# A change to a kernel

A Trainium2 kernel in raw Bass. Each change is traced through the code before it is run; then its result is given, and at the end why.

## The inputs

From the reference program:

~~~python
kernel_name = 'mk_flamingo_gated_d2_seqx_r4_41f237'
~~~

The reference program's inputs, by name, type and shape:

~~~text
x: float32 [2, 1024, 256]
ctx_1024: float32 [2, 77, 256]
fside_BxSxS2_0: float32 [2, 1024, 77]
g_xattn: float32 [2]
g_ffn: float32 [2]
L0_xattn_w_q: float32 [256, 256]
L0_xattn_w_k: float32 [256, 256]
L0_xattn_w_v: float32 [256, 256]
L0_xattn_w_o: float32 [256, 256]
L0_ffn_w1: float32 [1024, 256]
L0_ffn_w2: float32 [256, 1024]
L1_xattn_Wq: float32 [256, 256]
L1_xattn_bq: float32 [256]
L1_xattn_Wk: float32 [256, 256]
L1_xattn_bk: float32 [256]
L1_xattn_Wv: float32 [256, 256]
L1_xattn_bv: float32 [256]
L1_xattn_Wo: float32 [256, 256]
L1_xattn_bo: float32 [256]
L1_xattn_distance_scaling: float32 []
L1_ffn_router_w: float32 [8, 256]
L1_ffn_router_b: float32 [8]
L1_ffn_w1: float32 [8, 256, 1024]
L1_ffn_b1: float32 [8, 1024]
L1_ffn_w2: float32 [8, 1024, 256]
L1_ffn_b2: float32 [8, 256]
L1_ffn_gamma: float32 [256]
L1_ffn_beta: float32 [256]
~~~

## The kernel

This version passes the check below. Parts that the changes do not touch are left out, as marked.

~~~python
import numpy as np
from contextlib import ExitStack
import concourse.bass as bass
from concourse import mybir
F32, F16 = mybir.dt.float32, mybir.dt.float16
ALU = mybir.AluOpType
ACT = mybir.ActivationFunctionType
AX = mybir.AxisListType
B, S, D, H, KEYS, HID = 2, 1024, 256, 16, 77, 1024
HD = D // H
N = B * S
NT = N // 128
UR = 256
NU = N // UR
UPB = NU // B
DK = D // 128
FK = HID // 128
HH = H // 2
TPH = 5
KR = -(-HH * KEYS // TPH)
KC = KR * TPH
VW = HD + 1
VH0 = [t * KR // KEYS for t in range(TPH)]
VHN = [min(HH, ((t + 1) * KR - 1) // KEYS + 1) - VH0[t] for t in range(TPH)]
SLOTS = max(VHN)
SX = 16.0
SW = 16.0
SY = SX * SW
SK = 16.0
SSC = SY * SK / HD ** -0.5
SM = 1024.0
SV = 64.0
SONE = SV / SX
SHIFT = 8.0
MAGIC = 1.5 * 2.0 ** 23
EPS = 1e-5
def build(nc, io):
    es = ExitStack()
    with es:
        def sb(name, shape, dt=F32):
            return es.enter_context(nc.sbuf_tensor(name, shape, dt))
        def sem(name):
            return es.enter_context(nc.semaphore(name))
        id32 = sb("id32", [128, 128])
        id16 = sb("id16", [128, 128], F16)
# ... lines 46 to 54 left out
        wraw = {}
# ... lines 56 to 60 left out
        whl = {}
# ... lines 62 to 79 left out
        NSC = 5
# ... lines 81 to 99 left out
        xT = [sb(f"xT_{p}", [128, DK, N], F16) for p in ("hi", "lo")]
# ... lines 101 to 103 left out
        mT = sb("mT", [2 * H, 2, UR], F16)
# ... lines 105 to 110 left out
        xn = sb("xn", [128, 2, 2, D]); xnk = tw_raw[:, :, :].rearrange("p a (t d) -> p (a t) d", d=D)
        xq = sb("xq", [128, 2, 2, D], F16)
# ... lines 113 to 121 left out
        ps = [es.enter_context(nc.psum_tensor(f"ps{i}", [128, 512], F32)) for i in range(2)]
        psD2 = es.enter_context(nc.psum_tensor("psD", [128, 2, 512], F32))
        psBE = es.enter_context(nc.psum_tensor("psBE", [128, 2, 512], F32))
        psT = [es.enter_context(nc.psum_tensor(f"psT{i}", [128, 512], F32)) for i in range(2)]
        psQ, psG = ps
        psD = [psD2[:, i, :] for i in range(2)]
        def hps(n):
            return (psD2, psBE)[n % 2][:, :, :].rearrange("p b c -> p (b c)")
        def hTps(j):
            return (psT[0], psQ)[j][:, :].bitcast(F16)[:, 0:FK * 128].rearrange("p (c r) -> p c r", c=FK)
        def eps_(n):
            return (psD2[:, 0, :], psD2[:, 1, :], psBE[:, 0, :], psBE[:, 1, :])[n % 4]
# ... lines 134 to 151 left out
            def __init__(self, tag, names):
                self.s = {n: sem(f"{n}_{tag}") for n in names.split()}
            def __getitem__(self, n):
                return self.s[n]
        A = [Stage(f"a{l}", "pq pm pmT psc ppv poT pwo pxT qhi qlo mx ms mTc exp phi plo norm oTh oTl res app xn q1 xTh xTl")
             for l in (0, 1)]
        F = Stage("f0", "pm1 phT pm2 pxT gelu amax q1 hq hTc res xn xTh xTl")
        E = Stage("f1", "pm1 pm2 relu hhi hlo y var xgb out")
        L0 = Stage("l0", "xn pxT xTh xTl")
        C_ONES, C_ID, C_HMASK, C_SEL, C_VM, C_MIND, C_ID16, C_IDM, C_ALL = range(1, 10)
        def ge(eng, s, n):
            if n > 0:
                eng.wait_ge(s, n)
        def parts(tile, u):
            return [t[:, :, u * UR:(u + 1) * UR] for t in tile]
# ... lines 167 to 196 left out
        def _(pool):
            def link(i):
                n_pool[0] += 1
                i.then_inc(c_pool, 1)
                pool.wait_ge(c_pool, n_pool[0])
            def diag(t, v):
                link(nc.gpsimd.memset(t[:, :], 0.0))
                nc.gpsimd.affine_select(out=t[:, :], in_=t[:, :], compare_op=ALU.not_equal, fill=v, base=0,
                                        pattern=[[-1, 128]], channel_multiplier=1).then_inc(s_const, 1)
            def keys_low(l):
                pool.wait_ge(s_ks, l + 1)
                for c in range(DK):
                    for b in range(B):
                        i = nc.gpsimd.tensor_tensor(
                            kt[l][1][:, c, b, 0:HH * KEYS].rearrange("p (h k) -> p h k", h=HH),
                            ksp[1][:, c:c + 1, b * KEYS:(b + 1) * KEYS].to_broadcast([128, HH, KEYS]),
                            hmask[:, :].unsqueeze(2).to_broadcast([128, HH, KEYS]), ALU.mult)
                i.then_inc(s_ktl, 1)
            def rsqrt(n):
                pool.wait_ge(s_var, n + 1)
                nc.gpsimd.tensor_tensor(lns[:, n % 4, 1, :], lns[:, n % 4, 0, :], mhalf[:, :], ALU.pow).then_inc(s_rs, 1)
            nc.gpsimd.memset(epsc[:, 1:2], 1e-9)
            nc.gpsimd.memset(epsc[:, 3:4], MAGIC)
            def normalise(n, out, u, scale):
                rsqrt(n)
                g = lns[:, n % 4, :, :]
                pool.wait_ge(s_rs, n + 1)
                link(nc.gpsimd.tensor_tensor(g[:, 2, :], g[:, 1, :], g[:, 1, :], ALU.mult))
                link(nc.gpsimd.tensor_tensor(g[:, 3, :], g[:, 0, :], g[:, 2, :], ALU.mult))
                link(nc.gpsimd.tensor_scalar(g[:, 4, :], g[:, 3, :], -0.5 * scale, 1.5 * scale, ALU.mult, ALU.add))
                link(nc.gpsimd.tensor_tensor(g[:, 5, :], g[:, 4, :], g[:, 1, :], ALU.mult))
                link(nc.gpsimd.tensor_tensor(out, xs[:, 2 * u:2 * u + 2, :],
                                             mv[:, n % 4, :, 0:1].to_broadcast([128, 2, D]), ALU.subtract))
                return nc.gpsimd.tensor_tensor(out, out, g[:, 5, :].unsqueeze(2).to_broadcast([128, 2, D]), ALU.mult)
# ... lines 231 to 276 left out
            def plo_unit(l, u):
                a = A[l]
                for r in range(5):
                    n = 5 * u + r
                    pool.wait_ge(a["phi"], n + 1)
                    ge(pool, a["ppv"], 2 * (u - 1))
                    nc.gpsimd.tensor_tensor(pl[:, u % 2, 2 * r:2 * r + 2, :], p32[:, n % 4, :, :],
                                            ph[:, u % 2, 2 * r:2 * r + 2, :], ALU.subtract).then_inc(a["plo"], 1)
# ... lines 285 to 297 left out
            for u in range(NU):
                if u == 0:
                    pool.wait_ge(A[0]["xn"], 2 * NU)
                if u == 2:
                    pool.wait_ge(A[0]["psc"], 5 * NU)
                    keys_low(1)
                ge(pool, F["pxT"], u - 1)
                normalise(2 * NU + u, xn[:, u % 2, :, :], u, SX).then_inc(F["xn"], 1)
            pool.wait_ge(s_gsc, 3)
            pool.wait_ge(s_tw, 8)
            for s in range(NU + 3):
# ... lines 309 to 311 left out
                if 0 <= u < NU:
                    normalise(3 * NU + u, xnk[:, 2 * u:2 * u + 2, :], u, SX).then_inc(A[1]["xn"], 1)
            for u in range(NU):
                pool.wait_ge(A[1]["res"], u + 1)
# ... lines 316 to 321 left out
        def _(act):
# ... lines 323 to 334 left out
            def tables_kv(l):
# ... lines 336 to 345 left out
                ge(act, s_v, l)
                a_(v32[:, :, :], psD[1][0:KEYS, :].rearrange("p (b d) -> p b d", b=B), ACT.Copy, scale=SV).then_inc(s_v32, 1)
            def xT_hi(stage, u, bank=psT[1]):
                act.wait_ge(stage["pxT"], u + 1)
                a_(xT[0][:, :, u * UR:(u + 1) * UR], bank[:, :].rearrange("p (c r) -> p c r", c=DK),
                   ACT.Copy).then_inc(stage["xTh"], 1)
            act.wait_ge(s_const, C_ONES)
            a_(epsc[:, 0:1], epsc[:, 1:2], ACT.Copy)
            tables_kv(0)
            for u in (0, 1):
                w = "qo"[u]
                act.wait_ge(d_w[0, w], 16)
                a_(whl[0, w][0][:, :, :], wraw[0, w][:, :, :], ACT.Copy, scale=SW).then_inc(s_sph, 1)
                xT_hi(L0, u, psT[u])
            act.wait_ge(s_bc, 2)
            a_(gate[:, :], bc[:, 0:4], ACT.Tanh).then_inc(s_gate, 1)
            def setup(s, r):
                if s < 3 and r == (2 if s == 0 else 4):
                    xT_hi(L0, 2 * s + 2, psT[0])
                if s == 0 and r in (0, 2):
                    k = r // 2
                    raw, w, d = ((tw1_raw, tw1, d_tw1), (tw2_raw, tw2, d_tw2))[k]
                    act.wait_ge(d, 16)
                    a_(w[:, :, :], raw[:, :, :], ACT.Abs, accum_out=wsum[:, k:k + 1]).then_inc(s_abs, 1)
                if s in (3, 4) and r in (1, 2, 4, 5):
                    i = {1: 0, 2: 1, 4: 2, 5: 3}[r]
                    if s == 3 and i == 0:
                        act.wait_ge(s_ws, 1)
                        act.wait_ge(s_const, C_ALL)
                    k = s - 3
                    raw = tw_raw[:, k, i * 512:(i + 1) * 512]
                    a_(raw, raw, ACT.Identity, scale=wrs[:, k:k + 1], bias=epsc[:, 3:4]).then_inc(s_tr, 1)
                t = slice(r // 3 * NT // 2, (r // 3 + 1) * NT // 2)
                c = slice(r // 3 * N // 2, (r // 3 + 1) * N // 2)
                if s == 5 and r in (1, 4):
                    act.wait_ge(s_ln, 2)
                    act.wait_ge(s_gsc, 3)
                    a_(bN[:, t, :], distN[:, t, :], ACT.Copy, scale=dcol[:, 0:1])
                if s == 6 and r in (1, 4):
                    a_(bT[0][:, c], distT[:, c], ACT.Copy, scale=dcol[0:KEYS, 0:1]).then_inc(s_bt, 1)
                if s in (4, 5) and r == 3:
                    w = "qo"[s - 4]
                    act.wait_ge(d_w[1, w], 16)
                    a_(whl[1, w][0][:, :, :], wraw[1, w][:, :, :], ACT.Copy, scale=SW).then_inc(s_sph, 1)
            def expert_weights(s, r):
                raw, w, d = ((ew1_raw, ew1, d_ew1), (ew2_raw, ew2, d_ew2))[s - 2]
                if r == 1:
                    act.wait_ge(d, 16)
                n = w[0].shape[1] // 2
                i = r // 3
                a_(w[0][:, i * n:(i + 1) * n, :], raw[:, i * n:(i + 1) * n, :], ACT.Copy, scale=SW).then_inc(s_sph, 1)
            def attn_slot(l, s):
                a = A[l]
                u = s
                if u < NU:
                    act.wait_ge(a["pq"], u + 1)
                    ge(act, a["psc"], 5 * (u - 1))
                    for c in range(DK):
                        if l == 0:
                            i = a_(q[0][:, u % 2, c, :], psQ[:, c * UR:(c + 1) * UR], ACT.Copy)
                        else:
                            i = a_(q[0][:, u % 2, c, :], psQ[:, c * UR:(c + 1) * UR], ACT.Identity, bias=bqs[:, c:c + 1])
                    i.then_inc(a["qhi"], 1)
                u = s - 1
                if 0 <= u < NU:
                    act.wait_ge(a["pmT"], u + 1)
                    ge(act, a["psc"], 5 * (u - 1))
                    a_(mT[:, u % 2, :], psT[1][0:2 * H, 0:UR // 2].bitcast(F16), ACT.Copy).then_inc(a["mTc"], 1)
                u = s - 5
                if 0 <= u < NU:
                    if l == 0:
                        act.wait_ge(a["pxT"], u + 1)
                        a_(xT[0][:, :, u * UR:(u + 1) * UR],
                           psT[0][:, 0:256].bitcast(F16).rearrange("p (c r) -> p c r", c=DK),
                           ACT.Copy).then_inc(a["xTh"], 1)
                    else:
                        xT_hi(a, u, psT[0])
                for r in range(6):
                    if l == 0:
                        setup(s, r)
                    if l == 1 and s in (2, 3) and r in (1, 4):
                        expert_weights(s, r)
                    u = s - 1
                    n = 5 * u + r
                    if r < 5 and 0 <= u < NU:
                        act.wait_ge(a["psc"], n + 1)
                        ge(act, a["plo"], n - 3)
                        a_(p32[:, n % 4, :, :], psD[n % 2][0:KR, :].rearrange("p (t r) -> p t r", t=2),
                           ACT.Exp, scale=1.0 / SSC).then_inc(a["exp"], 1)
                    if r > 0 and 0 <= u < NU:
                        n -= 1
                        act.wait_ge(a["exp"], n + 1)
                        ge(act, a["ppv"], 2 * (u - 1))
                        a_(ph[:, u % 2, 2 * r - 2:2 * r, :], p32[:, n % 4, :, :], ACT.Copy).then_inc(a["phi"], 1)
                    u = s - 3
                    if r == 2 and 0 <= u < NU:
                        act.wait_ge(a["poT"], u + 1)
                        ge(act, a["pwo"], u - 1)
                        a_(oT[0][:, u % 2, :, :], psT[0][:, :].rearrange("p (c r) -> p c r", c=DK),
                           ACT.Copy).then_inc(a["oTh"], 1)
                    u = s - 4
                    if r == 5 and l == 0 and 0 <= u < NU:
                        act.wait_ge(a["xn"], 2 * u + 1)
                        for j in (0, 1):
                            i = a_(xn[:, u % 2, j, :], xn[:, u % 2, j, :], ACT.Identity, scale=am[:, 2, j:j + 1],
                                   bias=epsc[:, 3:4])
                        i.then_inc(a["q1"], 1)
            def ternary_first(s):
                f = F
                u = s
                if u < NU:
                    for j in (0, 1):
                        n = 2 * u + j
                        act.wait_ge(f["pm1"], n + 1)
                        if u > 0:
                            act.wait_ge(f["amax"], u)
                            act.wait_ge(f["q1"], 2 * u)
                        a_(h32[:, j, :], hps(n), ACT.Gelu, scale=dq1[:, n:n + 1]).then_inc(f["gelu"], 1)
                u = s - 1
                if 0 <= u < NU:
                    for j in (0, 1):
                        act.wait_ge(f["phT"], 2 * u + j + 1)
                        ge(act, f["pm2"], u - 1)
                        a_(hqT[:, u % 2, j, :, :], hTps(j), ACT.Copy).then_inc(f["hTc"], 1)
            def ternary_second(s):
                f = F
                u = s
                if u < NU:
                    for j in (0, 1):
                        n = 2 * u + j
                        act.wait_ge(f["amax"], u + 1)
                        ge(act, f["hq"], n - 1)
                        a_(hq1[:, j, :], h32[:, j, :], ACT.Identity, scale=ham[:, 2, j:j + 1], bias=epsc[:, 3:4]).then_inc(f["q1"], 1)
                u = s - 3
                if 0 <= u < NU:
                    xT_hi(f, u)
            def ternary_slot(s):
                ternary_first(s)
                ternary_second(s)
# ... lines 485 to 499 left out
            for s in range(NU + 2):
# ... lines 501 to 503 left out
                if s == 0:
                    act.wait_ge(d_dist, 32)
                    a_(distN[:, :, :], distN[:, :, :], ACT.Ln, bias=epsc[:, 1:2]).then_inc(s_ln, 1)
                    a_(distT[:, :], distT[:, :], ACT.Ln, bias=epsc[0:KEYS, 1:2]).then_inc(s_ln, 1)
                if s == NU:
                    tables_kv(1)
# ... lines 510 to 530 left out
        def _(dve):
            v = nc.vector
            def link(i):
                n_dve[0] += 1
                i.then_inc(c_dve, 1)
                dve.wait_ge(c_dve, n_dve[0])
            def stats(n, src, eps=EPS):
                for j in (0, 1):
                    i = v.bn_stats(st[:, n % 4, j, :], src[:, j, :])
                link(i)
                for j in (0, 1):
                    i = v.bn_aggr(mv[:, n % 4, j, :], st[:, n % 4, j, :])
                link(i)
                v.tensor_scalar(lns[:, n % 4, 0, :], mv[:, n % 4, :, 1], eps, None, ALU.add).then_inc(s_var, 1)
            def refine(n, scale):
                g = lns[:, n % 4, :, :]
                dve.wait_ge(s_rs, n + 1)
                link(v.tensor_tensor(g[:, 2, :], g[:, 1, :], g[:, 1, :], ALU.mult))
                link(v.tensor_tensor(g[:, 3, :], g[:, 0, :], g[:, 2, :], ALU.mult))
                link(v.tensor_scalar(g[:, 4, :], g[:, 3, :], -0.5 * scale, 1.5 * scale, ALU.mult, ALU.add))
                link(v.tensor_tensor(g[:, 5, :], g[:, 4, :], g[:, 1, :], ALU.mult))
                return g[:, 5, :]
            def apply(n, out, src, r):
                for j in (0, 1):
                    i = v.tensor_scalar(out[:, j, :], src[:, j, :], mv[:, n % 4, j, 0:1], r[:, j:j + 1],
                                        ALU.subtract, ALU.mult)
                return i
            def xT_lo(stage, u, bank=psT[1]):
                dve.wait_ge(stage["xTh"], u + 1)
                v.tensor_tensor(xT[1][:, :, u * UR:(u + 1) * UR], bank[:, :].rearrange("p (c r) -> p c r", c=DK),
                                xT[0][:, :, u * UR:(u + 1) * UR], ALU.subtract).then_inc(stage["xTl"], 1)
            def split_keys(l):
                dve.wait_ge(s_k32, l + 1)
                ge(dve, s_ktl, l)
                link(v.tensor_copy(ksp[0][:, :, :], k32[:, :, :]))
                v.tensor_tensor(ksp[1][:, :, :], k32[:, :, :], ksp[0][:, :, :], ALU.subtract).then_inc(s_ks, 1)
            def keys_high(l, i):
                c, b = divmod(i, B)
                if l == 1 and i == 0:
                    dve.wait_ge(A[0]["psc"], 5 * NU)
                v.tensor_tensor(kt[l][0][:, c, b, 0:HH * KEYS].rearrange("p (h k) -> p h k", h=HH),
                                ksp[0][:, c:c + 1, b * KEYS:(b + 1) * KEYS].to_broadcast([128, HH, KEYS]),
                                hmask[:, :].unsqueeze(2).to_broadcast([128, HH, KEYS]), ALU.mult).then_inc(s_kt, 1)
            def tables_v(l, step):
                if step == 0:
                    dve.wait_ge(s_v32, l + 1)
                    ge(dve, s_vop, 4 * l)
                    link(v.tensor_copy(vsp[0][:, :, 0:D], v32[:, :, :]))
                    v.tensor_tensor(vsp[1][:, :, 0:D], v32[:, :, :], vsp[0][:, :, 0:D], ALU.subtract).then_inc(s_v, 1)
                    return
                b, hf = divmod(step - 1, 2)
                dve.wait_ge(s_vop, 4 * l + step)
                for p in (0, 1):
                    src = psG[0:KR, p * 240:(p + 1) * 240].rearrange("p (t s d) -> p t s d", t=TPH, s=SLOTS)
                    i = v.tensor_tensor((vo, vlo)[p][l][:, b, hf, :, :, 0:HD], src,
                                        vm[:, :, :].unsqueeze(3).to_broadcast([KR, TPH, SLOTS, HD]), ALU.mult)
                i.then_inc(s_vo, 1)
                v.tensor_scalar(vo[l][:, b, hf, :, :, HD], vm[:, :, :], SM * SONE, None, ALU.mult).then_inc(s_vo, 1)
            def ln0_stats(u):
                dve.wait_ge(d_x[u], 16)
                stats(u, xs[:, 2 * u:2 * u + 2, :])
            def ln0_apply(u, r):
                ge(dve, L0["pxT"], u - 1)
                apply(u, xn[:, u % 2, :, :], xs[:, 2 * u:2 * u + 2, :], r).then_inc(L0["xn"], 1)
            def split_low(k, raw, hl):
                dve.wait_ge(s_sph, k)
                v.scalar_tensor_tensor(hl[1][:, :, :], raw[:, :, :], SW, hl[0][:, :, :],
                                       ALU.mult, ALU.subtract).then_inc(s_spl, 1)
# ... lines 599 to 614 left out
            def ln0_steps(s, r):
                u = 2 * s + 2 + r // 3
                if r % 3 == 2 and u + 2 < NU:
                    ln0_stats(u + 2)
                if r == (3 if s == 0 else 5):
                    xT_lo(L0, 2 * s + 2, psT[0])
            def small_columns(r):
                if r == 0:
                    dve.wait_ge(s_gate, 1)
                    dve.wait_ge(d_col, 16 * 6)
                    v.tensor_scalar(gsc[:, :], gate[:, :], 1.0 / SY, None, ALU.mult)
                    v.tensor_scalar(bqs[:, :], bq_c[:, :], SY, None, ALU.mult)
                    v.tensor_scalar(bks[:, :], bk_c[:, :], SK, None, ALU.mult)
                    v.tensor_scalar(b1s[:, :], b1_c[:, :], SX, None, ALU.mult)
                    link(v.tensor_scalar(dcol[:, :], bc[:, 4:5], -1.0, None, ALU.mult))
                    link(v.tensor_tensor(dcol[:, :], dcol[:, :], bc[:, 4:5], ALU.max))
                    v.tensor_scalar(dcol[:, :], dcol[:, :], -SX, None, ALU.mult).then_inc(s_gsc, 1)
                if r == 2:
                    v.tensor_scalar(gg[:, :], bc[:, NSC:NSC + D], gate[:, 3:4], None, ALU.mult)
                    v.tensor_scalar(gb[:, :], bc[:, NSC + D:], gate[:, 3:4], None, ALU.mult).then_inc(s_gsc, 1)
                if r == 5:
                    link(v.tensor_scalar(rows_s[:, :, :], rows_raw[:, :, :], SY, None, ALU.mult))
                    link(v.tensor_copy(rows[0][:, :, :], rows_s[:, :, :]))
                    v.tensor_tensor(rows[1][:, :, :], rows_s[:, :, :], rows[0][:, :, :], ALU.subtract).then_inc(s_gsc, 1)
            def ternary_scales():
                dve.wait_ge(s_wsp, 1)
                link(v.tensor_scalar(ws[:, :], psG[:, 0:2], 1.0 / (D * HID), EPS, ALU.mult, ALU.max))
                v.tensor_scalar(ws127[:, :], ws[:, :], 1.0 / 127.0, None, ALU.mult)
                v.reciprocal(wrs[:, :], ws[:, :]).then_inc(s_ws, 1)
            def ternary_round(k, i):
                raw, w = [t[:, :, :].rearrange("p c n -> p (c n)")[:, i * 512:(i + 1) * 512]
                          for t in ((tw1_raw, tw1), (tw2_raw, tw2))[k]]
                dve.wait_ge(s_tr, 4 * k + i + 1)
                link(v.tensor_scalar(raw, raw, MAGIC, 1.0, ALU.subtract, ALU.min))
                v.tensor_scalar(w, raw, -1.0, None, ALU.max).then_inc(s_tw, 1)
            def bias_low(i):
                c = slice(i * N // 2, (i + 1) * N // 2)
                dve.wait_ge(s_bt, i + 1)
                v.scalar_tensor_tensor(bT[1][:, c], distT[:, c], dcol[0:KEYS, 0:1], bT[0][:, c], ALU.mult,
                                       ALU.subtract).then_inc(s_bias, 1)
            def expert_weights_low(k, i):
                raw, w = ((ew1_raw, ew1), (ew2_raw, ew2))[k]
                c = slice(i * w[0].shape[1] // 2, (i + 1) * w[0].shape[1] // 2)
                dve.wait_ge(s_sph, 4 + 2 * k + i + 1)
                v.scalar_tensor_tensor(w[1][:, c, :], raw[:, c, :], SW, w[0][:, c, :], ALU.mult,
                                       ALU.subtract).then_inc(s_spl, 1)
            def quantise(l, u, step):
                a = A[l]
                if step == 3:
                    dve.wait_ge(a["app"], u + 1)
                    link(v.tensor_reduce(am[:, 0, :], xn[:, u % 2, :, :], AX.X, ALU.max, apply_absolute_value=True))
                elif step == 4:
                    link(v.tensor_scalar(am[:, 1, :], am[:, 0, :], EPS, None, ALU.max))
                    link(v.reciprocal(am[:, 3, :], am[:, 1, :]))
                    ge(dve, a["q1"], u)
                    v.tensor_scalar(dq1[:, 2 * u:2 * u + 2], am[:, 1, :], ws127[:, 0:1], None, ALU.mult)
                    v.tensor_scalar(am[:, 2, :], am[:, 3, :], 127.0, None, ALU.mult).then_inc(a["xn"], 1)
                elif step == 6:
                    dve.wait_ge(a["q1"], u + 1)
                    ge(dve, a["pxT"], u - 1)
                    v.tensor_scalar(xq[:, u % 2, :, :], xn[:, u % 2, :, :], MAGIC, None, ALU.subtract).then_inc(a["xn"], 1)
            def attn_slot(l, s, guess0):
                a = A[l]
                u = s
                if u < NU:
                    dve.wait_ge(a["qhi"], u + 1)
                    for c in range(DK):
                        if l == 0:
                            i = v.tensor_tensor(q[1][:, u % 2, c, :], psQ[:, c * UR:(c + 1) * UR], q[0][:, u % 2, c, :], ALU.subtract)
                        else:
                            i = v.scalar_tensor_tensor(q[1][:, u % 2, c, :], psQ[:, c * UR:(c + 1) * UR], bqs[:, c:c + 1],
                                                       q[0][:, u % 2, c, :], ALU.add, ALU.subtract)
                    i.then_inc(a["qlo"], 1)
                u = s - 5
                if l == 1 and 0 <= u < NU:
                    xT_lo(a, u, psT[0])
                for r in range(6):
                    j, k = divmod(r, 3)
                    if s < NU:
                        n = 6 * s + r
                        hn = (6, 6, 4)[k]
                        dve.wait_ge(a["pm"], n + 1)
# ... lines 697 to 700 left out
                    if r == 2 and 0 <= u < NU:
                        dve.wait_ge(a["oTh"], u + 1)
                        v.tensor_tensor(oT[1][:, u % 2, :, :], psT[0][:, :].rearrange("p (c r) -> p c r", c=DK),
                                        oT[0][:, u % 2, :, :], ALU.subtract).then_inc(a["oTl"], 1)
                    if l == 0 and s < 3:
                        ln0_steps(s, r)
                    if l == 0 and 0 <= s - 4 < NU:
                        quantise(l, s - 4, r)
                    if l == 0 and s == 1 and r in (0, 2, 5):
                        small_columns(r)
                    if s == 1 and 1 <= r < 5:
                        if l == 0 and r == 1:
                            dve.wait_ge(s_const, C_VM)
                        tables_v(l, r)
                    if l == 0 and s in (4, 5) and 1 <= r < 5:
                        ternary_round(s - 4, r - 1)
                    if l == 0 and s == 7 and r in (1, 4):
                        bias_low(r // 3)
                    if l == 0 and s in (5, 6) and r == 1:
                        split_low(s - 2, wraw[1, "qo"[s - 5]], whl[1, "qo"[s - 5]])
                    if l == 1 and s in (3, 4) and r in (2, 5):
                        expert_weights_low(s - 3, r // 3)
                u = s
                if u < NU:
                    dve.wait_ge(a["mx"], 6 * u + 6)
                    ge(dve, a["pmT"], u - 1)
                    link(v.tensor_scalar(m32[:, :, :], mx[:, u % 2, :, :], 1.0 / SM, -SHIFT * SSC / SM, ALU.mult, ALU.add))
                    link(v.tensor_copy(mhl[:, u % 2, :, 0:H], m32[:, :, :]))
                    v.tensor_tensor(mhl[:, u % 2, :, H:2 * H], m32[:, :, :], mhl[:, u % 2, :, 0:H], ALU.subtract).then_inc(a["ms"], 1)
                if l == 0 and 0 <= s - 4 < NU:
                    quantise(l, s - 4, 6)
                u = s - 3
                if 0 <= u < NU:
                    x_u = xs[:, 2 * u:2 * u + 2, :]
                    dve.wait_ge(a["pwo"], u + 1)
                    v.scalar_tensor_tensor(x_u, psG[:, :].rearrange("p (j d) -> p j d", j=2), gsc[:, l:l + 1], x_u,
                                           ALU.mult, ALU.add).then_inc(a["res"], 1)
# ... lines 738 to 743 left out
                        dve.wait_ge(a["ppv"], 2 * u + j + 1)
                        ge(dve, a["poT"], u - 1)
                        bank = psBE[:, j, 0:H * VW].rearrange("p (h c) -> p h c", c=VW)
                        link(v.reciprocal(rec[:, j, :], bank[:, :, HD]))
                        v.tensor_tensor(o32[:, u % 2, j, :].rearrange("p (h d) -> p h d", h=H), bank[:, :, 0:HD],
                                        rec[:, j, :].unsqueeze(2).to_broadcast([128, H, HD]), ALU.mult).then_inc(a["norm"], 1)
            def ternary_first(s):
                f = F
                u = s
                if u < NU:
                    g = ham
                    for j in (0, 1):
                        n = 2 * u + j
                        dve.wait_ge(f["gelu"], n + 1)
                        i = v.tensor_reduce(g[:, 0, j:j + 1], h32[:, j, :], AX.X, ALU.max, apply_absolute_value=True)
                    link(i)
                    link(v.tensor_scalar(g[:, 1, :], g[:, 0, :], EPS, None, ALU.max))
                    link(v.reciprocal(g[:, 3, :], g[:, 1, :]))
                    ge(dve, f["q1"], 2 * u)
                    v.tensor_scalar(dq2[:, 2 * u:2 * u + 2], g[:, 1, :], ws127[:, 1:2], gate[:, 2:3], ALU.mult, ALU.mult)
                    v.tensor_scalar(g[:, 2, :], g[:, 3, :], 127.0, None, ALU.mult).then_inc(f["amax"], 1)
# ... lines 765 to 787 left out
            def ternary_slot(s):
                ternary_first(s)
                ternary_second(s)
# ... lines 791 to 852 left out
        def _(pe):
            mm, tr = nc.tensor.matmul, nc.tensor.transpose
            def x_transposes(src, done, bank=psT[1]):
                for j in (0, 1):
                    for c in range(DK):
                        i = tr(bank[:, c * UR + j * 128:c * UR + j * 128 + 128], src[:, j, c * 128:(c + 1) * 128], id32[:, :])
                i.then_inc(done, 1)
# ... lines 860 to 880 left out
            def tables_vo(l, k):
                b, hf = divmod(k, 2)
                if k == 0:
                    pe.wait_ge(s_v, l + 1)
                    if l == 0:
                        pe.wait_ge(s_bc, 2)
                    else:
                        pe.wait_ge(F["res"], NU)
                else:
                    pe.wait_ge(s_vo, 8 * l + 2 * k - 1)
                for p in (0, 1):
                    for t in range(TPH):
                        h0 = hf * HH + VH0[t]
                        i = mm(psG[0:KR, p * 240 + t * 48:p * 240 + t * 48 + 48], sel[:, t * KR:(t + 1) * KR],
                               vsp[p][:, b, h0 * HD:(h0 + SLOTS) * HD], start=(p == 0 and t == 0), stop=(p == 1 and t == TPH - 1))
                i.then_inc(s_vop, 1)
            def ln0_transposes(u):
                pe.wait_ge(L0["xn"], u + 1)
                if u > 1:
                    pe.wait_ge(L0["xTh"], u)
                    pe.wait_ge(L0["xTl"], u)
                x_transposes(xn[:, u % 2, :, :], L0["pxT"], psT[1] if u == 1 else psT[0])
# ... lines 903 to 909 left out
            def scores(l, u, r):
                a, b = A[l], u // UPB
                if r == 0:
                    pe.wait_ge(a["qhi"], u + 1)
                    pe.wait_ge(a["qlo"], u + 1)
                    pe.wait_ge(a["mTc"], u + 1)
                    if u == 0:
                        pe.wait_ge(s_v32, l + 1)
                        pe.wait_ge(s_ktl, l + 1)
                n = 5 * u + r
                ge(pe, a["exp"], n - 1)
                for k in (0, 1):
                    hf, t = divmod(2 * r + k, TPH)
                    o = psD[n % 2][0:KR, k * UR:(k + 1) * UR]
                    c = slice(t * KR, (t + 1) * KR)
                    mm(o, mind[:, hf, c], mT[:, u % 2, :], start=(k == 0), stop=False)
                    if l == 1:
                        for p in (0, 1):
                            mm(o, sel[:, c], bT[p][:, u * UR:(u + 1) * UR], start=False, stop=False)
                    mm(o, kt[l][0][:, hf, b, c], q[0][:, u % 2, hf, :], start=False, stop=False)
                    mm(o, kt[l][0][:, hf, b, c], q[1][:, u % 2, hf, :], start=False, stop=False)
                    i = mm(o, kt[l][1][:, hf, b, c], q[0][:, u % 2, hf, :], start=False, stop=(k == 1))
                i.then_inc(a["psc"], 1)
            def maxima(l, u, r):
                a, b = A[l], u // UPB
                j, k = divmod(r, 3)
                n = 6 * u + r
                if r == 0:
                    pe.wait_ge(a["qhi"], u + 1)
                    if u == 0:
                        pe.wait_ge(s_kt, 4 * l + 4)
                ge(pe, a["mx"], n - 1)
                if r < 2:
                    ge(pe, a["norm"], 2 * u - 4)
                hn = (6, 6, 4)[k]
                first = True
                if l == 1:
                    mm(psBE[:, n % 2, 0:hn * KEYS], idm[:, :],
                       bN[:, 2 * u + j:2 * u + j + 1, :].to_broadcast([128, hn, KEYS]), start=True, stop=False)
                    first = False
                for hf, c0, c1, o0 in (((0, 0, 6, 0),), ((0, 6, 8, 0), (1, 0, 4, 2)), ((1, 4, 8, 0),))[k]:
                    i = mm(psBE[:, n % 2, o0 * KEYS:(o0 + c1 - c0) * KEYS], q[0][:, u % 2, hf, j * 128:(j + 1) * 128],
                           kt[l][0][:, hf, b, c0 * KEYS:c1 * KEYS], start=first, stop=(k != 1 or hf == 1))
                    first = False
                i.then_inc(a["pm"], 1)
            def values(l, u):
# ... lines 956 to 959 left out
                pe.wait_ge(a["plo"], 5 * u + 5)
                pe.wait_ge(a["mx"], min(6 * (u + 3), 6 * NU))
                for j in (0, 1):
                    rows_ = slice(j * 128, (j + 1) * 128)
# ... lines 964 to 976 left out
            def project(l, u):
                a = A[l]
                pe.wait_ge(a["oTh"], u + 1)
                pe.wait_ge(a["oTl"], u + 1)
                ge(pe, a["res"], u)
                w = whl[l, "o"]
# ... lines 983 to 994 left out
                i.then_inc(a["pwo"], 1)
            def queries(l, u):
                a = A[l]
                ge(pe, a["qhi"], u)
                ge(pe, a["qlo"], u)
                xh, xl = parts(xT, u)
                w = whl[l, "q"]
                for c in range(DK):
                    for k in range(DK):
                        for x_, w_ in ((xh, 0), (xl, 0), (xh, 1)):
                            i = mm(psQ[:, c * UR:(c + 1) * UR], w[w_][:, k, c * 128:(c + 1) * 128], x_[:, k, :],
                                   start=(c == 0 and k == 0 and x_ is xh and w_ == 0), stop=(c == k == DK - 1 and w_ == 1))
                i.then_inc(a["pq"], 1)
            def outputs_transposed(l, u):
                a = A[l]
                if not 0 <= u < NU:
                    return
                if l == 0 and u == 0:
                    pe.wait_ge(L0["xTl"], NU)
                pe.wait_ge(a["norm"], 2 * u + 2)
                ge(pe, a["xTh"], u - 1)
                if l == 1:
                    ge(pe, a["xTl"], u - 1)
                ge(pe, a["oTh"], u)
                ge(pe, a["oTl"], u)
                for j in (0, 1):
                    for c in range(DK):
                        i = tr(psT[0][:, c * UR + j * 128:c * UR + j * 128 + 128],
                               o32[:, u % 2, j, c * 128:(c + 1) * 128], id32[:, :])
                i.then_inc(a["poT"], 1)
            def attn_slot(l, s):
                    a = A[l]
                    if s < NU:
                        before(l, s)
                        queries(l, s)
                    u = s - 1
                    if 0 <= u < NU:
                        pe.wait_ge(a["ms"], u + 1)
                        ge(pe, a["mTc"], u)
                        if l == 1 and u < 2:
                            pe.wait_ge(F["xTl"], NU - 1 + u)
                        if l == 0 and u == 0:
                            pe.wait_ge(s_const, C_ID16)
                            pe.wait_ge(L0["xTl"], 2)
                        for j in (0, 1):
                            i = tr(psT[1][0:2 * H, j * 64:(j + 1) * 64].bitcast(F16), mhl[:, u % 2, j, :], id16[:, :])
                        i.then_inc(a["pmT"], 1)
                    u = s - 5
                    if 0 <= u < NU:
                        pe.wait_ge(a["xn"], (2 if l == 0 else 1) * (u + 1))
                        ge(pe, a["xTh"], u)
                        if l == 1:
                            ge(pe, a["xTl"], u)
                        if l == 0:
                            ge(pe, F["hTc"], 2 * (s - NU - 2) - 1)
                            for j in (0, 1):
                                for c in range(DK):
                                    i = tr(psT[0][:, (c * UR + j * 128) // 2:(c * UR + j * 128) // 2 + 64].bitcast(F16),
                                           xq[:, u % 2, j, c * 128:(c + 1) * 128], id16[:, :])
                            i.then_inc(a["pxT"], 1)
                        else:
                            x_transposes(xnk[:, 2 * u:2 * u + 2, :], a["pxT"], psT[0])
                    for r in range(6):
                        if r < 5 and 0 <= s - 1 < NU:
                            scores(l, s - 1, r)
                        if s < NU:
                            maxima(l, s, r)
                        if r == 1:
                            outputs_transposed(l, s - 3)
                        if s == 1 and 1 <= r < 5:
                            tables_vo(l, r - 1)
                        if l == 0 and s < 3 and r == (1 if s == 0 else 3):
                            ln0_transposes(2 * s + 2)
                    if 0 <= s - 3 < NU:
                        if s == 3 and l == 0:
                            pe.wait_ge(s_spl, 2)
                            pe.wait_ge(s_ws, 1)
                        project(l, s - 3)
                    if 0 <= s - 2 < NU:
                        values(l, s - 2)
                    if l == 0 and s < 3:
                        ln0_transposes(2 * s + 3)
            def before(l, u):
                pe.wait_ge((L0, F)[l]["xTl"], u + 1)
                if u == 0:
                    pe.wait_ge(s_spl, (1, 4)[l])
                    if l == 0:
                        pe.wait_ge(s_bc, 1)
                    else:
                        pe.wait_ge(s_const, C_ALL)
                        pe.wait_ge(s_bias, 2)
                        pe.wait_ge(F["hTc"], 2 * NU)
                        pe.wait_ge(F["gelu"], 2 * NU)
                if u == 2 and l == 0:
                    pe.wait_ge(s_abs, 2)
                    pe.wait_ge(s_vo, 8)
                    mm(psG[:, 0:2], ones32[:, :], wsum[:, :], start=True, stop=True).then_inc(s_wsp, 1)
            def ternary_first(s):
                f = F
                if s == 0:
                    pe.wait_ge(s_tw, 8)
                    pe.wait_ge(A[0]["norm"], 2 * NU)
                    pe.wait_ge(s_k32, 2)
                    pe.wait_ge(s_v32, 2)
                if s == 2:
                    pe.wait_ge(A[0]["res"], NU)
                u = s
                if u < NU:
                    for j in (0, 1):
                        n = 2 * u + j
                        pe.wait_ge(A[0]["xTh"], u + 1)
                        ge(pe, f["gelu"], n - 1)
                        for c in (0, 1):
                            for k in range(DK):
                                i = mm(hps(n)[:, c * 512:(c + 1) * 512], xT[0][:, k, n * 128:(n + 1) * 128],
                                       tw1[:, k, c * 512:(c + 1) * 512], start=(k == 0), stop=(k == DK - 1))
                        i.then_inc(f["pm1"], 1)
                u = s - 1
                if 0 <= u < NU:
                    for j in (0, 1):
                        n = 2 * u + j
                        pe.wait_ge(f["hq"], n + 1)
                        pe.wait_ge(A[0]["xTh"], min(u + 6, NU))
                        ge(pe, f["hTc"], 2 * u - 1 + j)
                        for c in range(FK):
                            i = tr(hTps(j)[:, c, :], hq[:, u % 2, j, c * 128:(c + 1) * 128], id16[:, :])
                        i.then_inc(f["phT"], 1)
            def ternary_second(s):
                f = F
                u = s - 2
                if 0 <= u < NU:
                    pe.wait_ge(f["hTc"], 2 * u + 2)
                    ge(pe, f["res"], u)
                    for j in (0, 1):
# ... lines 1129 to 1133 left out
                if 0 <= u < NU:
                    pe.wait_ge(f["xn"], u + 1)
                    pe.wait_ge(A[0]["xTh"], NU)
                    ge(pe, f["xTh"], u)
                    ge(pe, f["xTl"], u)
                    x_transposes(xn[:, u % 2, :, :], f["pxT"])
            def ternary_slot(s):
                ternary_first(s)
                ternary_second(s)
            def expert_slot(s):
# ... lines 1144 to 1150 left out
                if u < NU:
                    xh, xl = parts(xT, u)
                    pe.wait_ge(A[1]["xTl"], u + 1)
                    for r in range(4):
                        n = 4 * u + r
# ... lines 1156 to 1202 left out
_OUT = ((B, S, D), "float32")
def kernel(**inputs):
# ... lines 1205 to 1225 left out
    io = {k: nc.dram_tensor(f"in_{k}", v.shape, mybir.dt.from_np(v.dtype), kind="ExternalInput").ap()
          for k, v in arrays.items()}
    io["out"] = nc.dram_tensor("out_0", (N, D), F32, kind="ExternalOutput").ap()
# ... lines 1229 to 1232 left out
~~~

## The check

Each version is built for the chip and then run in the instruction-level simulator with its race detector on. The run must end, and the outputs must be finite and agree with the reference within bounds. A version can fail by a data race, a semaphore race, a deadlock, NaN or inf, wrong values, a read of memory that it has not written, or a refusal by the build. The simulator fills memory that was never written with NaN and refuses most reads of bytes that still belong to an earlier tile.

## Change 1, to the kernel above

~~~diff
--- before.py
+++ after.py
@@ -396,6 +396,11 @@
                 a_(w[0][:, i * n:(i + 1) * n, :], raw[:, i * n:(i + 1) * n, :], ACT.Copy, scale=SW).then_inc(s_sph, 1)
             def attn_slot(l, s):
                 a = A[l]
+                u = s - 1
+                if 0 <= u < NU:
+                    act.wait_ge(a["pmT"], u + 1)
+                    ge(act, a["psc"], 5 * (u - 1))
+                    a_(mT[:, u % 2, :], psT[1][0:2 * H, 0:UR // 2].bitcast(F16), ACT.Copy).then_inc(a["mTc"], 1)
                 u = s
                 if u < NU:
                     act.wait_ge(a["pq"], u + 1)
@@ -406,20 +411,6 @@
                         else:
                             i = a_(q[0][:, u % 2, c, :], psQ[:, c * UR:(c + 1) * UR], ACT.Identity, bias=bqs[:, c:c + 1])
                     i.then_inc(a["qhi"], 1)
-                u = s - 1
-                if 0 <= u < NU:
-                    act.wait_ge(a["pmT"], u + 1)
-                    ge(act, a["psc"], 5 * (u - 1))
-                    a_(mT[:, u % 2, :], psT[1][0:2 * H, 0:UR // 2].bitcast(F16), ACT.Copy).then_inc(a["mTc"], 1)
-                u = s - 5
-                if 0 <= u < NU:
-                    if l == 0:
-                        act.wait_ge(a["pxT"], u + 1)
-                        a_(xT[0][:, :, u * UR:(u + 1) * UR],
-                           psT[0][:, 0:256].bitcast(F16).rearrange("p (c r) -> p c r", c=DK),
-                           ACT.Copy).then_inc(a["xTh"], 1)
-                    else:
-                        xT_hi(a, u, psT[0])
                 for r in range(6):
                     if l == 0:
                         setup(s, r)
@@ -443,13 +434,22 @@
                         ge(act, a["pwo"], u - 1)
                         a_(oT[0][:, u % 2, :, :], psT[0][:, :].rearrange("p (c r) -> p c r", c=DK),
                            ACT.Copy).then_inc(a["oTh"], 1)
-                    u = s - 4
-                    if r == 5 and l == 0 and 0 <= u < NU:
+                    u = s - 5
+                    if r == 1 and l == 0 and 0 <= u < NU:
                         act.wait_ge(a["xn"], 2 * u + 1)
                         for j in (0, 1):
                             i = a_(xn[:, u % 2, j, :], xn[:, u % 2, j, :], ACT.Identity, scale=am[:, 2, j:j + 1],
                                    bias=epsc[:, 3:4])
                         i.then_inc(a["q1"], 1)
+                u = s - 5
+                if 0 <= u < NU:
+                    if l == 0:
+                        act.wait_ge(a["pxT"], u + 1)
+                        a_(xT[0][:, :, u * UR:(u + 1) * UR],
+                           psT[0][:, 0:256].bitcast(F16).rearrange("p (c r) -> p c r", c=DK),
+                           ACT.Copy).then_inc(a["xTh"], 1)
+                    else:
+                        xT_hi(a, u, psT[0])
             def ternary_first(s):
                 f = F
                 u = s
@@ -660,19 +660,28 @@
                                        ALU.subtract).then_inc(s_spl, 1)
             def quantise(l, u, step):
                 a = A[l]
-                if step == 3:
+                if step == 0:
                     dve.wait_ge(a["app"], u + 1)
                     link(v.tensor_reduce(am[:, 0, :], xn[:, u % 2, :, :], AX.X, ALU.max, apply_absolute_value=True))
-                elif step == 4:
                     link(v.tensor_scalar(am[:, 1, :], am[:, 0, :], EPS, None, ALU.max))
                     link(v.reciprocal(am[:, 3, :], am[:, 1, :]))
                     ge(dve, a["q1"], u)
                     v.tensor_scalar(dq1[:, 2 * u:2 * u + 2], am[:, 1, :], ws127[:, 0:1], None, ALU.mult)
                     v.tensor_scalar(am[:, 2, :], am[:, 3, :], 127.0, None, ALU.mult).then_inc(a["xn"], 1)
-                elif step == 6:
+                else:
                     dve.wait_ge(a["q1"], u + 1)
                     ge(dve, a["pxT"], u - 1)
                     v.tensor_scalar(xq[:, u % 2, :, :], xn[:, u % 2, :, :], MAGIC, None, ALU.subtract).then_inc(a["xn"], 1)
+            def later_stages(l, s):
+                if l == 0 and 4 <= s < 8:
+                    for i in (0, 1):
+                        ternary_round(*divmod(2 * (s - 4) + i, 4))
+                if l == 0 and s in (5, 6):
+                    split_low(s - 2, wraw[1, "qo"[s - 5]], whl[1, "qo"[s - 5]])
+                if l == 0 and s in (7, 8):
+                    bias_low(s - 7)
+                if l == 1 and 3 <= s < 7:
+                    expert_weights_low(*divmod(s - 3, 2))
             def attn_slot(l, s, guess0):
                 a = A[l]
                 u = s
@@ -685,9 +694,6 @@
                             i = v.scalar_tensor_tensor(q[1][:, u % 2, c, :], psQ[:, c * UR:(c + 1) * UR], bqs[:, c:c + 1],
                                                        q[0][:, u % 2, c, :], ALU.add, ALU.subtract)
                     i.then_inc(a["qlo"], 1)
-                u = s - 5
-                if l == 1 and 0 <= u < NU:
-                    xT_lo(a, u, psT[0])
                 for r in range(6):
                     j, k = divmod(r, 3)
                     if s < NU:
@@ -704,22 +710,14 @@
                                         oT[0][:, u % 2, :, :], ALU.subtract).then_inc(a["oTl"], 1)
                     if l == 0 and s < 3:
                         ln0_steps(s, r)
-                    if l == 0 and 0 <= s - 4 < NU:
-                        quantise(l, s - 4, r)
+                    if l == 0 and r == 3 and 0 <= s - 5 < NU:
+                        quantise(l, s - 5, 1)
                     if l == 0 and s == 1 and r in (0, 2, 5):
                         small_columns(r)
                     if s == 1 and 1 <= r < 5:
                         if l == 0 and r == 1:
                             dve.wait_ge(s_const, C_VM)
                         tables_v(l, r)
-                    if l == 0 and s in (4, 5) and 1 <= r < 5:
-                        ternary_round(s - 4, r - 1)
-                    if l == 0 and s == 7 and r in (1, 4):
-                        bias_low(r // 3)
-                    if l == 0 and s in (5, 6) and r == 1:
-                        split_low(s - 2, wraw[1, "qo"[s - 5]], whl[1, "qo"[s - 5]])
-                    if l == 1 and s in (3, 4) and r in (2, 5):
-                        expert_weights_low(s - 3, r // 3)
                 u = s
                 if u < NU:
                     dve.wait_ge(a["mx"], 6 * u + 6)
@@ -728,7 +726,7 @@
                     link(v.tensor_copy(mhl[:, u % 2, :, 0:H], m32[:, :, :]))
                     v.tensor_tensor(mhl[:, u % 2, :, H:2 * H], m32[:, :, :], mhl[:, u % 2, :, 0:H], ALU.subtract).then_inc(a["ms"], 1)
                 if l == 0 and 0 <= s - 4 < NU:
-                    quantise(l, s - 4, 6)
+                    quantise(l, s - 4, 0)
                 u = s - 3
                 if 0 <= u < NU:
                     x_u = xs[:, 2 * u:2 * u + 2, :]
@@ -747,6 +745,10 @@
                         link(v.reciprocal(rec[:, j, :], bank[:, :, HD]))
                         v.tensor_tensor(o32[:, u % 2, j, :].rearrange("p (h d) -> p h d", h=H), bank[:, :, 0:HD],
                                         rec[:, j, :].unsqueeze(2).to_broadcast([128, H, HD]), ALU.mult).then_inc(a["norm"], 1)
+                u = s - 5
+                if l == 1 and 0 <= u < NU:
+                    xT_lo(a, u, psT[0])
+                later_stages(l, s)
             def ternary_first(s):
                 f = F
                 u = s
@@ -1005,6 +1007,25 @@
                             i = mm(psQ[:, c * UR:(c + 1) * UR], w[w_][:, k, c * 128:(c + 1) * 128], x_[:, k, :],
                                    start=(c == 0 and k == 0 and x_ is xh and w_ == 0), stop=(c == k == DK - 1 and w_ == 1))
                 i.then_inc(a["pq"], 1)
+            def input_transposed(l, u):
+                a, s = A[l], u + 5
+                if not 0 <= u < NU:
+                    return
+                ge(pe, a["oTh"], min(s - 2, NU))
+                ge(pe, a["oTl"], min(s - 2, NU))
+                pe.wait_ge(a["xn"], (2 if l == 0 else 1) * (u + 1))
+                ge(pe, a["xTh"], u)
+                if l == 1:
+                    ge(pe, a["xTl"], u)
+                if l == 0:
+                    ge(pe, F["hTc"], 2 * (s - NU - 2) - 1)
+                    for j in (0, 1):
+                        for c in range(DK):
+                            i = tr(psT[0][:, (c * UR + j * 128) // 2:(c * UR + j * 128) // 2 + 64].bitcast(F16),
+                                   xq[:, u % 2, j, c * 128:(c + 1) * 128], id16[:, :])
+                    i.then_inc(a["pxT"], 1)
+                else:
+                    x_transposes(xnk[:, 2 * u:2 * u + 2, :], a["pxT"], psT[0])
             def outputs_transposed(l, u):
                 a = A[l]
                 if not 0 <= u < NU:
@@ -1012,9 +1033,9 @@
                 if l == 0 and u == 0:
                     pe.wait_ge(L0["xTl"], NU)
                 pe.wait_ge(a["norm"], 2 * u + 2)
-                ge(pe, a["xTh"], u - 1)
+                ge(pe, a["xTh"], u - 2)
                 if l == 1:
-                    ge(pe, a["xTl"], u - 1)
+                    ge(pe, a["xTl"], u - 2)
                 ge(pe, a["oTh"], u)
                 ge(pe, a["oTl"], u)
                 for j in (0, 1):
@@ -1024,9 +1045,6 @@
                 i.then_inc(a["poT"], 1)
             def attn_slot(l, s):
                     a = A[l]
-                    if s < NU:
-                        before(l, s)
-                        queries(l, s)
                     u = s - 1
                     if 0 <= u < NU:
                         pe.wait_ge(a["ms"], u + 1)
@@ -1039,21 +1057,9 @@
                         for j in (0, 1):
                             i = tr(psT[1][0:2 * H, j * 64:(j + 1) * 64].bitcast(F16), mhl[:, u % 2, j, :], id16[:, :])
                         i.then_inc(a["pmT"], 1)
-                    u = s - 5
-                    if 0 <= u < NU:
-                        pe.wait_ge(a["xn"], (2 if l == 0 else 1) * (u + 1))
-                        ge(pe, a["xTh"], u)
-                        if l == 1:
-                            ge(pe, a["xTl"], u)
-                        if l == 0:
-                            ge(pe, F["hTc"], 2 * (s - NU - 2) - 1)
-                            for j in (0, 1):
-                                for c in range(DK):
-                                    i = tr(psT[0][:, (c * UR + j * 128) // 2:(c * UR + j * 128) // 2 + 64].bitcast(F16),
-                                           xq[:, u % 2, j, c * 128:(c + 1) * 128], id16[:, :])
-                            i.then_inc(a["pxT"], 1)
-                        else:
-                            x_transposes(xnk[:, 2 * u:2 * u + 2, :], a["pxT"], psT[0])
+                    if s < NU:
+                        before(l, s)
+                        queries(l, s)
                     for r in range(6):
                         if r < 5 and 0 <= s - 1 < NU:
                             scores(l, s - 1, r)
@@ -1061,6 +1067,8 @@
                             maxima(l, s, r)
                         if r == 1:
                             outputs_transposed(l, s - 3)
+                        if r == 4:
+                            input_transposed(l, s - 5)
                         if s == 1 and 1 <= r < 5:
                             tables_vo(l, r - 1)
                         if l == 0 and s < 3 and r == (1 if s == 0 else 3):
~~~

### Trace

1. Diff, in order.
- ACT `attn_slot`: the `mTc` copy (psT[1] to `mT`) moves ahead of `qhi`. The `xTh` copy (psT[0] to `xT[0]`) moves to the slot end. `q1` moves from slot u+4, r=5 to slot u+5, r=1.
- DVE `quantise`: steps 3 and 4 merge into step 0 and step 6 becomes the else branch. They are called at the end of slot u+4 and at r=3 of slot u+5.
- DVE `later_stages`: `ternary_round`, `split_low`, `bias_low` and `expert_weights_low` move to slot ends. `xT_lo` for l=1 moves there too.
- PE: `input_transposed` at r=4 adds `oTh`/`oTl` waits; `outputs_transposed` waits for `xTh`/`xTl` at u-2 instead of u-1; `pmT` precedes `queries`.

2. Does psT[0] stay exclusive between the two PE writers? In slot s, `outputs_transposed(s-3)` writes at r=1. The preceding input transpose is unit s-6 in slot s-1. Its reader's count is `xTh` = s-5, and `ge(pe, a["xTh"], u - 2)` with u=s-3 gives s-5. At s=5 the value is 0, and no input unit exists before it. At s=6 it is 1, at s=10 it is 5. For l=1, `xTl` has the same counts. The weakened number matches the new order.

3. Does the input transpose at r=4 overwrite unit s-3 of `oT`? `ge(pe, a["oTh"], min(s - 2, NU))` asks for s-2, which is unit s-3 finished: 3 at s=5, 8 at s=10, 8 at s=11 and 12. `oTl` likewise. Both readers of the bank are covered.

4. The bank is also `hTps(0)`. The `hTc` expression gives 1 at s=11 and 3 at s=12, so it fits `ternary_first(s-10)` preceding slot s on PE. At s=11, phT of unit 0 asks A[0]["xTh"] >= min(6,8)=6, which is unit 5, transposed at slot 10. Slot 10's later `oTh`/`oTl` reads were awaited before that transpose. At s=12 it asks 7, which is unit 6 of slot 11. The next phT asks 8. In the other direction, the `hTc` wait was kept in `input_transposed`. This closes on those counts.

5. The quantisation chain, unit 0. DVE at the end of slot 4 waits `app` >= 1, writes `am`, and `xn` becomes 1. ACT slot 5 r=1 waits `xn` >= 1 and makes `q1` 1. DVE slot 5 r=3 waits `q1` >= 1 and makes `xn` 2. PE slot 5 r=4 waits `xn` >= 2. ACT at slot end waits `pxT` >= 1.
Unit 1's step 0 comes after unit 0's else branch, so the counts stay 2u+1, 2u+2. `am[:, 2]` of unit 1 is overwritten after `q1` >= 1. The removed split between steps 3 and 4 keeps its `link` waits.

6. Can those waits close a cycle in slot 5? ACT r=2 needs `poT` 3, issued at PE r=1. PE r=1 needs `norm` 6, made at the end of DVE's earlier slot. DVE reaches r=3 through `qhi`, `pm` and `oTh`. ACT reaches r=1 through `psc`, which PE supplies before r=4. PE's scores at r=4 need `exp` >= n-1, n=5(s-1)+4, meaning the exps of r <= 2, which ACT issues without needing `pxT`. Maxima at r=4 needs `mx` for r <= 2, issued by DVE before its r=3 quantise. PE stops at r=4 only after the earlier matmuls. ACT's r=3 exp needs the r=3 scores, already issued. No cycle.

7. At l=0 slot 10: ACT r=1 needs `xn` 11 from the end of DVE slot 9, DVE r=3 gives 12, PE asks 12, ACT makes `xTh` 6. Slot 11 gives 14 and 7. Slot 12 needs `xn` 16, whose else branch now sits in DVE `attn_slot(0, 12, ...)`. Formerly DVE's last useful slot for l=0 was 11 (`quantise(7, 6)`), while ACT and PE already needed slot 12. The DVE loop that calls the slots is left out. Were it to stop at 11, PE would wait for ever. No printed line shows that, so it remains a risk rather than a finding.

8. Does `pmT` before `queries` lose a guard? `before(l, s)` waited `xTl` >= s+1 first. The psT[1] users are L0 unit 1, covered by `pe.wait_ge(L0["xTl"], 2)`, and the F units, covered by `NU - 1 + u`: 7, then 8. F's unit 7 transposed between slots 1 and 2 would be safe because `scores` waits `mTc` >= 1 first. PE waits `ms` = s, from the end of DVE slot s-1. DVE slot s needs `qhi` s+1, after ACT's `mTc`, after `pmT`: a forward chain.
The psG sum matmul in `before(0, 2)` now follows a wait for `ms` >= 2. `ternary_scales` needs that sum. Its call is left out, and a call before slot 1's `ms` line would close a cycle; the printed code around that line has none.

9. The moved weights. `ternary_round` takes (0,0),(0,1) at s=4 through (1,2),(1,3) at s=7; `s_tr` reaches 8 by ACT slot 4. `s_tw` 8 is needed by PE's ternary start and by Pool before `xnk` overwrites `tw_raw`; both wait for it. `split_low` at s=5, 6 waits `s_sph` 3 and 4, set in ACT slots 4 and 5, with `s_spl` 4 awaited at l=1. `bias_low(0)`, `(1)` at s=7, 8 wait `s_bt` 1, 2 from ACT slot 6, and `s_bias` 2 is awaited. `expert_weights_low` runs (0,0),(0,1),(1,0),(1,1) against `s_sph` 5 to 8, set in ACT slots 2 and 3. The wait in the expert stage is left out; the total increments are unchanged.

10. Is `xT` overwritten while queries read it? The unit-u write follows `pxT` u+1 in slot u+5. Unit u's `pq` was awaited by ACT in slot u. For l=1, `xT_lo` still waits `xTh` u+1. Pool's reuse of `xn` is partly left out. The `xn` counts keep their meaning, and unit u-2's xq is produced in slot u+3, before quantise of u waits for `app`. The `mv` ring is four deep: unit u's `app` is awaited in slot u+4 and ring reuse comes near slot u+7.

11. Bank conflicts: the Trainium skill's PSUM page says two engines on one bank and quadrant at once raise an error, even read against read. On psT[0], ACT's `oTh`, DVE's `oTl`, the PE input transpose, ACT's `xTh` and then DVE's `xTl` are chained by semaphores. On psT[1], PE and ACT alternate by `mTc`. Operand shapes and engines are unchanged.

12. Weighing: every changed count matches the new order. The riskiest access is the r=4 transpose into psT[0], closed by `ge(pe, a["oTl"], min(s - 2, NU))`. What stays open is whether DVE runs slot 12 of l=0; a failure there would be a deadlock. The version is expected to pass.

Verdict before the run: it passes the check (chance of passing: 77 in 100).

### Result

The version passed the check.

## Why change 1 passed

A near version deadlocked:

~~~text
DeadlockException: Deadlock detected!
simulate(): machine quiescent with 11 timeline(s) still parked — deadlock:
  Core 0: ACT waits for PE, PE waits for ACT.
  Core 0: ACT is stuck at I-1116 (EventSemaphore, just before kernel.py:424): psc_a0 (Sem159) is 22 and must be >= 23. PE I-4363 (Matmult, kernel.py:933) would add 1, but comes 12 instructions after I-4350, where PE is stuck; 17 more instructions would add to it.
  Core 0: PE is stuck at I-4350 (EventSemaphore, just before kernel.py:1043): xTh_a0 (Sem179) is 0 and must be >= 1. ACT I-1145 (Activation, kernel.py:448) would add 1, but comes 19 instructions after I-1116, where ACT is stuck; 7 more instructions would add to it.
[cut]
~~~

From that version to this one:

~~~diff
--- before.py
+++ after.py
@@ -1034,7 +1034,7 @@
                     pe.wait_ge(L0["xTl"], NU)
                 pe.wait_ge(a["norm"], 2 * u + 2)
-                ge(pe, a["xTh"], u - 1)
+                ge(pe, a["xTh"], u - 2)
                 if l == 1:
-                    ge(pe, a["xTl"], u - 1)
+                    ge(pe, a["xTl"], u - 2)
                 ge(pe, a["oTh"], u)
                 ge(pe, a["oTl"], u)
~~~

It could most easily have broken at psT[0]. In the attention slots from s=5 on, two PE functions write it, `outputs_transposed` at r=1 and `input_transposed` at r=4, while the ACT copy that raises `xTh` now stands at the slot end.

In slot 5, `outputs_transposed(l, 2)` runs. The line `ge(pe, a["xTh"], u - 2)` asks for 0, so PE goes on. In slot s the value is s-5. That is exactly the input units 0 to s-6 transposed in earlier slots, so the bank stays protected. In the other direction, `ge(pe, a["oTh"], min(s - 2, NU))` and its `oTl` twin make the r=4 transpose wait for both readers of unit s-3.

The near version kept `u - 1`, and its message shows the cycle. PE waits for `xTh_a0` >= 1 in slot 5. ACT is stuck at `psc_a0` 22, needing 23, which is the exp of n=22 (unit 4, r=2). PE has issued scores r=0 and r=1, giving 22, and the r=2 matmuls come after its stuck wait. ACT's `xTh` copy comes after all six r trips, and it also needs `pxT` from PE's r=4. The code's in-order queues decide it: a wait may ask only for work that its supplier can reach without the waiter's later instructions.

On a chip. No chip run of this version is shown, and a pass in the simulator leaves that open.

The trace in hindsight. The forecast was right. Steps 2, 3 and 6 carry it. Step 2 recounts `xTh` as s-5 (0 at s=5, 1 at s=6, 5 at s=10), step 3 gives the `oTh` counts, and step 6 walks slot 5 for a cycle. Step 2 treats `u - 2` only as bank protection and never says that `u - 1` would hang; the near run adds that.



The pass settles step 7's doubt: DVE does reach slot 12 of l=0, since `xn` 16 is needed there. It also settles step 8's doubt, that the unseen `ternary_scales` call makes no cycle. Step 4's slot pairing, step 6's place for `norm`, step 8's interleaving and step 10's `mv` reuse rested on left-out lines.

To carry over. When a copy that frees a shared PSUM bank moves to the end of a slot, recount every wait on its semaphore for that slot, both for protecting the bank and for whether the supplier can reach the increment without the waiter's later instructions.
